# A change to a kernel

A Trainium2 kernel in raw Bass. Each change is traced through the code before it is run; then its result is given, and at the end why.

## The inputs

From the reference program:

~~~python
kernel_name = 'mk_xattn_ffn_d2_seqx_r4_2d2a1c'
~~~

The reference program's inputs, by name, type and shape:

~~~text
x: float32 [8, 256, 256]
ctx_1024: float32 [8, 256, 256]
L0_xattn_igate_w: float32 [8, 768]
L0_xattn_igate_b: float32 [8]
L0_xattn_fgate_w: float32 [8, 768]
L0_xattn_fgate_b: float32 [8]
L0_xattn_norm_w: float32 [256]
L0_ffn_Wg: float32 [256, 32]
L0_ffn_W1: float32 [32, 256, 128]
L0_ffn_W2: float32 [32, 128, 256]
L0_ffn_W3: float32 [32, 256, 128]
L0_ffn_Ws1: float32 [256, 256]
L0_ffn_Ws2: float32 [256, 256]
L0_ffn_Ws3: float32 [256, 256]
L1_xattn_pe: float32 [512, 64]
L1_xattn_W_in: float32 [256, 256]
L1_xattn_b_in: float32 [256]
L1_xattn_g_ln: float32 [256]
L1_xattn_beta_ln: float32 [256]
L1_xattn_Wp1: float32 [64, 320]
L1_xattn_bp1: float32 [320]
L1_xattn_Wp2: float32 [320, 256]
L1_xattn_bp2: float32 [256]
L1_xattn_a: float32 [1]
L1_xattn_g1: float32 [256]
L1_xattn_be1: float32 [256]
L1_xattn_W1a: float32 [256, 512]
L1_xattn_b1a: float32 [512]
L1_xattn_W1b: float32 [512, 256]
L1_xattn_b1b: float32 [256]
L1_xattn_g2: float32 [256]
L1_xattn_be2: float32 [256]
L1_xattn_W2a: float32 [256, 512]
L1_xattn_b2a: float32 [512]
L1_xattn_W2b: float32 [512, 256]
L1_xattn_b2b: float32 [256]
L1_ffn_w_router: float32 [256, 8]
L1_ffn_w_gating: float32 [256, 8]
L1_ffn_w_gate: float32 [8, 256, 1024]
L1_ffn_w_up: float32 [8, 256, 1024]
L1_ffn_w_down: float32 [8, 1024, 256]
~~~

## The kernel

This version passes the check below. Parts that the changes do not touch are left out, as marked.

~~~python
import concourse.bass as bass
from concourse import mybir
from contextlib import ExitStack
F32 = mybir.dt.float32
F32R = mybir.dt.float32r
BF16 = mybir.dt.bfloat16
U32 = mybir.dt.uint32
I32 = mybir.dt.int32
ALU = mybir.AluOpType
ACT = mybir.ActivationFunctionType
AXX = mybir.AxisListType.X
P = 128
B, SEQ, D = 8, 256, 256
NT = B * SEQ // P
NH, DH = 8, 32
E0, TOPK = 32, 4
# ... lines 17 to 19 left out
BLK = 512
UW = 3 * BLK
EPS = 1e-5
ARENA = 212800 // 64 * 64
U_FA, U_FB, U_L1 = 1, 3, 5
N_L1 = 32
TILES = B * SEQ * TOPK // P + E0
PAIRS = TILES // 2
EW = 3 * D
RING = 6
# ... lines 30 to 38 left out
def build(nc, dram, out_d):
    ctx = ExitStack()
    with ctx:
# ... lines 42 to 45 left out
        def at(name, shape, dt=F32, off=None):
            n = 2 if dt == BF16 else 4
            for s in shape[1:]:
                n *= s
            n = (n + 63) // 64 * 64
            if off is None:
                off = top[0]
                top[0] += n
            start[name], end[name] = off, off + n
            return nc.alloc_sbuf_tensor_at(name, shape, dt, offset=off)
        x = at("x", [P, NT, D])
        dcw = at("dcw", [P, NT, D])
        ya = at("ya", [P, NT, D])
        xn = at("xn", [P, NT, D])
        xTH = at("xTH", [P, 2, NT * P], F32R)
        xTL = at("xTL", [P, 2, NT * P], F32R)
        wS = at("wS", [P, 2, UW])
        wH = at("wH", [P, 2, UW], F32R)
        wL = at("wL", [P, 2, UW], F32R)
# ... lines 65 to 90 left out
        tilen = at("tilen", [P, TILES])
        rt = at("rt", [P, 4, E0])
# ... lines 93 to 98 left out
        etf = at("etf", [1, 2, TILES])
        words = at("words", [1, PAIRS + 4], I32)
        ptab = at("ptab", [1, E0], I32)
# ... lines 102 to 105 left out
        wg0L = at("wg0L", [P, 2, E0], F32R)
# ... lines 107 to 124 left out
        eS = at("eS", [P, 3, EW])
# ... lines 126 to 128 left out
        kT = at("kT", [P, 2, NT * P], F32, start["xTL"])
        qM = at("qM", [P, 12, SEQ], F32, start["wS"])
        gateW = at("gateW", [P, 4, B, P], F32, start["wH"])
# ... lines 132 to 142 left out
        MHL = at("MHL", [P, 256], F32R, end["ones"])
        id2 = at("id2", [P, 64], F32, end["MHL"])
        hC = at("hC", [P, B, 512], F32, start["xn"])
# ... lines 146 to 151 stand in the diff
        bT = at("bT", [P, 2, D], F32R, start["bcv"])
        oT = at("oT", [P, P], F32R, start["tri"])
        bf = at("bf", [P, 2, D], F32R, start["sc1"])
# ... lines 155 to 159 left out
        scA = at("scA", [P, NT], F32, end["u8"])
        ofA = at("ofA", [P, NT], F32, end["scA"])
        scN = at("scN", [P, 3, NT], F32, end["ofA"])
        ofN = at("ofN", [P, 3, NT], F32, end["scN"])
        assert end["fH"] <= end["eS"] and end["fL0"] <= end["xn"] and end["ofN"] <= end["sc2"] and end["oT"] <= end["tri"]
        eHL = at("eHL", [P, RING, 2, EW], F32R, start["wS"])
        assert end["eHL"] <= end["wL"]
        eFlat = eHL[:, :, :, :].rearrange("p r a c -> p (r a c)")
        xl = at("xl", [P, 4, 2, D], F32, start["ya"])
# ... lines 169 to 173 left out
        cmpt = at("cmpt", [1, TILES, E0], F32, start["dcw"])
        upf = at("upf", [1, PAIRS + 4], F32, end["cmpt"])
        downf = at("downf", [1, PAIRS + 4], F32, end["upf"])
        downw = at("downw", [1, PAIRS + 4], I32, end["downf"])
        lgT = at("lgT", [E0, NT * P], F32, start["vext"])
        yg = at("yg", [P, 4, TOPK, D], F32, start["vext"])
        assert end["yg"] <= end["vext"]
        zn = at("zn", [P, B, 2, D], F32, start["ya"])
        Zs = at("Zs", [P, 2, 4, 512], F32, start["wS"])
        FZ = at("FZ", [P, 4, FT], F32, end["Zs"])
        sS = at("sS", [P, UW], F32, start["wH"] + 4 * UW)
# ... lines 185 to 201 left out
        assert end["FZ"] <= start["sS"] and end["sL"] <= end["wL"] and end["WG"] <= end["hH"]
# ... lines 203 to 205 left out
        def sem(name):
            return ctx.enter_context(nc.semaphore(name))
        x_loaded = sem("x_loaded")
# ... lines 209 to 214 stand in the diff
        out_stored = sem("out_stored")
        var_done = sem("var_done")
        std_done = sem("std_done")
# ... lines 218 to 265 left out
        xT_copied = sem("xT_copied")
        xT_high = sem("xT_high")
        xT_low = sem("xT_low")
# ... lines 269 to 275 left out
        counts_done = sem("counts_done")
        cw_done = sem("cw_done")
        bias_ready = sem("bias_ready")
# ... lines 279 to 284 stand in the diff
        counts_read = sem("counts_read")
        slots_done = sem("slots_done")
        table_done = sem("table_done")
# ... lines 288 to 305 left out
        tile_done = sem("tile_done")
        gathered = [sem(f"gathered{i}") for i in range(4)]
        combined = sem("combined")
        w_high = sem("w_high")
        w_low = sem("w_low")
        up_done = sem("up_done")
# ... lines 312 to 329 left out
        def f32(ap):
            return ap.bitcast(F32)
        def blocks(t, slot, plain):
            v = t[:, slot, :].rearrange("p (a c) -> p a c", c=BLK)
            return v[:, 0:3:2, :] if plain else v
        @block.sync
        def _(sp):
            xv = dram["x"].rearrange("b (h p) d -> p (b h) d", p=P)
            cv = dram["ctx"].rearrange("b (h p) d -> p (b h) d", p=P)
            sp.dma_start(ident[:, :], dram["ident"]).then_inc(const_loaded, 16)
            sp.dma_start(x[:, :, :], xv).then_inc(x_loaded, 16)
            sp.dma_start(cx[:, :, :], cv).then_inc(ctx_loaded, 16)
            for t, n in ((gwt, "gw"), (gbias, "gbias"), (maskT, "maskT"), (bcv, "bcv"), (cols, "cols"), (iot, "iot"), (tilen, "tilen"),
                         (tri, "tri"), (wg0, "wg0"), (wg1, "wg1"), (alog, "alog"), (nl, "nl")):
                sp.dma_start(t[tuple(slice(None) for _ in t.shape)], dram[n]).then_inc(const_loaded, 16)
            def load(u, slot, src, plain=False):
                wait(sp, w_low, u - 1)
                sp.dma_start(blocks(wS, slot, plain), src.rearrange("p (a c) -> p a c", c=BLK)).then_inc(stage_loaded[slot], 16)
            sp.wait_ge(zero_done, 1)
            zv = xs_d.rearrange("(a p c) d -> a p (c d)", p=P, c=UW // D)
            for a in range(TILES * D // UW):
                sp.dma_start(zv[a], qM[:, 6:12, :].rearrange("p i c -> p (i c)")).then_inc(zeros_stored, 16)
            sp.wait_ge(gates_done, 1)
            sp.wait_ge(vext_done, 1)
            for t, n in ((FZ, "fz"), (FW, "fw"), (Win, "win"), (peT, "pet"), (Wp1, "wp1"), (Wp2, "wp2")):
                sp.dma_start(t[tuple(slice(None) for _ in t.shape)], dram[n]).then_inc(conv_loaded, 16)
            sp.wait_ge(pv_done, B * NH)
            sp.dma_start(GI[:, :, :], dram["gi"]).then_inc(inverse_loaded, 16)
            sp.wait_ge(zlin_done, B)
# ... lines 359 to 370 stand in the diff
            ov = out_d.rearrange("b (h p) d -> p (b h) d", p=P)
            for g in range(4):
                sp.wait_ge(evac_done, 4 * (M_L1 + 4 * N_L1) - 16 + 4 * (g + 1))
                sp.dma_start(ov[:, 4 * g:4 * g + 4, :], x[:, 4 * g:4 * g + 4, :]).then_inc(out_stored, 16)
            sp.wait_ge(out_stored, 64)
        @block.vector
        def _(dve):
            steps = [0]
            def link(ins):
                steps[0] += 1
                ins.then_inc(dve_step, 1)
                dve.wait_ge(dve_step, steps[0])
            lns = [0]
            def layernorm(src, dst, counted=False, between=None):
# ... lines 385 to 399 left out
                for n in range(NT):
                    dve.tensor_scalar(dst[:, n, :], src[:, n, :], mv[:, n, 0:1], rs[:, n:n + 1],
                                      ALU.subtract, ALU.mult).then_inc(norm_done, 1)
# ... lines 403 to 441 left out
            dve.tensor_copy(sel[:, :, :], id2[:, :].unsqueeze(2).to_broadcast([P, 64, P])).then_inc(sel_done, 1)
# ... lines 443 to 514 left out
            def split_gates():
# ... lines 516 to 518 left out
                dve.tensor_tensor(wg1L[:, :, :], wg1[:, :, :], f32(wg1H[:, :, :]), ALU.subtract).then_inc(gate_split, 1)
# ... lines 520 to 556 left out
            dve.tensor_tensor(sc0[:, :, :], lg, bc(m1, E0), ALU.subtract).then_inc(shifted_done, 1)
# ... lines 558 to 568 left out
            io = iot[:, :].unsqueeze(1).to_broadcast([P, NT, E0])
            link(dve.tensor_tensor(sc1[:, :, :], io, bc(ixf[:, :, 0], E0), ALU.is_equal))
            for k in range(1, TOPK):
                link(dve.tensor_tensor(sc2[:, :, :], io, bc(ixf[:, :, k], E0), ALU.is_equal))
# ... lines 573 to 579 left out
            link(dve.tensor_tensor(rt[:, 0, :], sc2[:, NT - 1, :], tot[:, NT - 1, :], ALU.add))
            dve.tensor_tensor(sc2[:, :, :], ps[:, 6, :].rearrange("p (n e) -> p n e", n=NT), sc2[:, :, :], ALU.add).then_inc(counts_read, 1)
            dve.wait_ge(counts_read, 1)
            link(dve.tensor_scalar(rt[:, 0, :], rt[:, 0, :], float(CAP), None, ALU.min))
            link(dve.tensor_scalar(cmp8[:, 0, :], tilen[:, 0:8], float(P), None, ALU.mult))
            link(dve.tensor_copy(cmp8[:, 1:E0, :], cmp8[:, 0:1, :].to_broadcast([P, E0 - 1, 8])))
            link(dve.tensor_tensor(cmp8[:, :, :], rt[:, 0, :].unsqueeze(2).to_broadcast([P, E0, 8]), cmp8[:, :, :], ALU.is_gt))
            link(dve.tensor_reduce(rt[:, 1, :], cmp8[:, :, :], AXX, ALU.add))
            link(dve.memset(rt[:, 0, :], 1.0))
            link(dve.tensor_tensor_scan(rt[:, 2, :], rt[:, 0, :], rt[:, 1, :], 0.0, ALU.mult, ALU.add))
            link(dve.tensor_tensor(rt[:, 3, :], rt[:, 2, :], rt[:, 1, :], ALU.subtract))
            link(dve.tensor_scalar(rt[:, 3, :], rt[:, 3, :], float(P), None, ALU.mult))
            link(dve.tensor_scalar(sc3[:, :, :], sc2[:, :, :], float(CAP), FAR, ALU.is_ge, ALU.mult))
            link(dve.tensor_tensor(sc2[:, :, :], sc2[:, :, :], sc3[:, :, :], ALU.add))
            link(dve.tensor_tensor(sc2[:, :, :], sc2[:, :, :], rt[:, 3:4, :].to_broadcast([P, NT, E0]), ALU.add))
            for k in range(TOPK):
                link(dve.tensor_tensor(sc1[:, :, :], io, bc(ixf[:, :, k], E0), ALU.is_equal))
                link(dve.tensor_tensor(sc1[:, :, :], sc1[:, :, :], sc2[:, :, :], ALU.mult))
                link(dve.tensor_reduce(slk[:, :, k], sc1[:, :, :], AXX, ALU.add))
                dve.tensor_copy(idS[:, :, k], slk[:, :, k]).then_inc(slots_done, 1)
            link(dve.tensor_scalar(okk[:, :, :], slk[:, :, :], 0.5 * FAR, None, ALU.is_lt))
# ... lines 601 to 639 stand in the diff
                fh = n % 2
                z = Zs[0:FT, n % 2, :, :].rearrange("p a (b d) -> p a b d", b=2)
                m = tv[0:FT, :, :].rearrange("p a (b d) -> p a b d", b=2)
                def w(first, step):
                    return WG[0:FT, 2 * first + fh:8:2 * step, :].unsqueeze(2).to_broadcast([FT, 4 // step, 2, D])
# ... lines 645 to 647 left out
                link(dve.tensor_tensor(tv[0:FT, 0::2, :], tv[0:FT, 0::2, :], tv[0:FT, 1::2, :], ALU.subtract))
# ... lines 649 to 655 left out
            def tile_low(q, b):
                dve.wait_ge(tT_high, q + 1)
                wait(dve, tU_done, q - 1)
                dve.tensor_tensor(hL[:, b, :], ps[:, b, :], f32(hH[:, b, :]), ALU.subtract).then_inc(tT_low, 1)
# ... lines 660 to 664 left out
            def hidden_low(q, b):
                dve.wait_ge(tH_high, q + 1)
                wait(dve, tile_done, pairs_done(q - 1))
                dve.tensor_tensor(rhL[:, b, :, :], ps[:, 4 + b, 0:D].rearrange("p (t c) -> p t c", t=2), f32(rhH[:, b, :, :]),
                                  ALU.subtract).then_inc(tH_low, 1)
            def tile_out(q, b, ring, stored):
                dve.wait_ge(tile_done, pairs_done(q + 1))
# ... lines 672 to 697 left out
            def combine(n):
                dve.wait_ge(gathered[n % 4], 64 * (n // 4 + 1))
                for k in range(TOPK):
                    last = dve.scalar_tensor_tensor(x[:, n, :], yg[:, n % 4, k, :], wk[:, n, k:k + 1], x[:, n, :], ALU.mult, ALU.add)
                    if k < TOPK - 1:
                        link(last)
                last.then_inc(combined, 1)
# ... lines 705 to 712 left out
            def scales(kind, src, g):
# ... lines 714 to 720 left out
                if kind == "A":
# ... lines 722 to 725 left out
                    dve.tensor_copy(scA[:, r], y8[:, 0:4])
                    dve.tensor_tensor(scN[:, j, r], y8[:, 0:4], y8[:, 4:8], ALU.mult)
                    link(dve.scalar_tensor_tensor(ofA[:, r], mv[:, r, 0], -1.0, y8[:, 0:4], ALU.mult, ALU.mult))
                    dve.tensor_tensor(ofN[:, j, r], ofA[:, r], y8[:, 4:8], ALU.mult).then_inc(scaled[kind], 1)
# ... lines 730 to 734 left out
            def turned_low(kind, g):
                for c in range(2):
                    dve.wait_ge(xT_copied, 8 + 2 * turn(kind, g) + c + 1)
                    src = ps[:, 2 + c, :] if kind == "L" else tF[:, c, :]
                    dve.tensor_tensor(xTL[:, c, g * 512:(g + 1) * 512], src, f32(xTH[:, c, g * 512:(g + 1) * 512]),
                                      ALU.subtract).then_inc(xT_low, 1)
            def ffn_low(kind, g, c):
                n = FIRST + 4 * BLOCKS.index((kind, g)) + c
                dve.wait_ge(silu_done, n + 1)
                dve.tensor_tensor(hL[:, n % 2, :], hF[:, n % 2, :], f32(hH[:, n % 2, :]), ALU.subtract).then_inc(h_low, 1)
            def block_out(kind, g):
                pos = BLOCKS.index((kind, g))
# ... lines 747 to 753 stand in the diff
                    acc = ps[:, 4 + 2 * (pos % 2) + t // 2, (t % 2) * D:(t % 2 + 1) * D]
                    dve.tensor_tensor(dst[:, 4 * g + t, :], acc, dst[:, 4 * g + t, :], ALU.add).then_inc(evac_done, 1)
                dve.wait_ge(evac_done, 4 * (M_FA + pos + 1))
                if kind == "A":
                    t = ya[:, 4 * g:4 * g + 4, :]
                    dve.tensor_tensor(t, t, dcw[:, 4 * g:4 * g + 4, :], ALU.mult).then_inc(block_added, 1)
                    dve.wait_ge(block_added, g + 1)
                    scales("B", ya, g)
# ... lines 762 to 764 left out
            link(dve.tensor_tensor(bh[:, :, :], bcv[:, 0:2, :], f32(bf[:, :, :]), ALU.subtract))
            link(dve.tensor_scalar(bh[:, :, :], bh[:, :, :], ident[:, 1:2], None, ALU.mult))
            link(dve.scalar_tensor_tensor(bT[:, :, :], f32(bf[:, :, :]), ident[:, 0:1], bh[:, :, :], ALU.mult, ALU.add))
            dve.tensor_tensor(oT[:, :], ident[:, 0:1].to_broadcast([P, P]), ident[:, 1:2].to_broadcast([P, P]), ALU.add).then_inc(bias_ready, 1)
            dve.wait_ge(bias_ready, 1)
            for n in range(4):
# ... lines 771 to 791 stand in the diff
                if g >= 1:
# ... lines 793 to 806 stand in the diff
            turned_low("B", 3)
            turned_low("L", 2)
            for c in range(4):
                ffn_low("B", 3, c)
# ... lines 811 to 814 left out
            smb = sm[:, :, :].unsqueeze(3).to_broadcast([P, NT, 2, E1])
            dve.wait_ge(logits_done, 2)
            link(dve.tensor_reduce(sm[:, :, :], l1, AXX, ALU.max))
            link(dve.tensor_tensor(s1, l1, smb, ALU.subtract))
            dve.tensor_scalar(s1[:, :, 1, :], s1[:, :, 1, :], 10.0, None, ALU.mult).then_inc(shifted_done, 1)
            dve.wait_ge(exp_done, 2)
            link(dve.tensor_reduce(sm[:, :, :], s1, AXX, ALU.add))
# ... lines 822 to 824 left out
            link(dve.tensor_reduce(sm2[:, :], sc1[:, :, 0:8], AXX, ALU.add))
# ... lines 826 to 831 left out
            def expert_step(it, local):
                n, b = it * 16 + (8 * U_L1 + local), local % 2
# ... lines 834 to 839 left out
            def expert_low(it, local):
                n, b = it * 16 + (8 * U_L1 + local), local % 2
                dve.wait_ge(h_high, n + 1 - PLAIN)
                dve.tensor_tensor(hL[:, b, :], hF[:, b, :], f32(hH[:, b, :]), ALU.subtract).then_inc(h_low, 1)
            def mixed(it, pair, half):
                m = it * 8 + (M_L1 + pair)
                dve.wait_ge(down_done, it * 16 + (8 * U_L1 + 2 * pair + 2))
# ... lines 847 to 866 left out
        def _(act):
# ... lines 868 to 876 left out
            def mix_copy(j, dst):
                act.wait_ge(mixT_done, j + 1)
                act.activation(dst, ps[:, j % 4, :], ACT.Identity).then_inc(mixT_copied, 1)
# ... lines 880 to 886 left out
            act.activation(rg[:, :], ps[:, 4, 0:256], ACT.Identity, bias=gbias[:, :]).then_inc(gates_copied, 1)
# ... lines 888 to 890 left out
            act.activation(r3[64:, :], r2[64:, :], ACT.Ln, bias=1.0).then_inc(softplus_done, 1)
            act.wait_ge(logf_done, 1)
            act.activation(rF[0:64, :], rF[64:, :], ACT.Copy).then_inc(logf_moved, 1)
# ... lines 894 to 902 left out
            for i in range(B * NH):
# ... lines 904 to 906 left out
                act.activation(Dm[:, i % 2, 256:384], ps[:, 2 + i % 2, 256:384], ACT.Exp, bias=aT[:, 1, i:i + 1]).then_inc(decay_done, 1)
# ... lines 908 to 913 left out
            act.activation(rstd[:, :, :, :], rstd[:, :, :, :], ACT.Exp, scale=-0.5).then_inc(head_rstd, 1)
            act.activation(ea[:, :], alog[:, :], ACT.Exp).then_inc(window_done, 1)
            act.wait_ge(window_done, 1)
            act.activation(wnd[:, :], nl[:, :], ACT.Exp, scale=ea[:, :]).then_inc(window_done, 1)
# ... lines 918 to 923 left out
            act.activation(ea[:, :], alog[:, :], ACT.Copy).then_inc(window_done, 1)
            act.wait_ge(filtF_done, 1)
            act.activation(WF[0:FT, :, :].rearrange("p e d -> p (e d)"), ps[0:FT, 0:4, :].rearrange("p a c -> p (a c)"),
                           ACT.Copy).then_inc(filtF_copied, 1)
            for g in range(4):
                deviation_group(g)
            def transposed(r, gain=None, offset=None, groups=range(4)):
                for j in range(2 * groups[0], 2 * groups[-1] + 2):
# ... lines 932 to 937 left out
                    else:
                        last = act.activation(tF[:, c, :], ps[:, j % 4, :], ACT.Identity,
                                              scale=cols[:, gain + c:gain + c + 1], bias=cols[:, offset + c:offset + c + 1])
                    last.then_inc(xT_copied, 1)
            def copy_logits(q, width):
                for g in range(4):
                    act.wait_ge(logitsT_done, 4 * q + g + 1)
                    act.activation(lgT[0:width, g * 512:(g + 1) * 512], ps[0:width, 4 + g, :], ACT.Copy).then_inc(logitsT_copied, 1)
            def split_high(u, slot, loaded, plain=False):
                act.wait_ge(stage_loaded[slot], loaded)
                wait(act, down_done, (u - 1) * 8)
                act.activation(blocks(wH, slot, plain), blocks(wS, slot, plain), ACT.Copy).then_inc(w_high, 1)
            def silu(n, b, muls):
                wait(act, mul_done, n - 1 - muls)
                act.wait_ge(up_done, n + 1)
# ... lines 953 to 958 left out
            act.wait_ge(stage_loaded[0], 16)
            act.activation(sH[:, :], sS[:, :], ACT.Copy).then_inc(w_high, 1)
            for i in range(8):
                silu(i, i % 2, 0)
            def inverse_copy(q):
                for h in range(2):
                    act.wait_ge(inv_done, 2 * (q + 1))
                    act.activation(dcw[:, 4 * q + h:4 * q + 4:2, :], ps[:, 4 + 2 * (q % 2) + h, :].rearrange("p (b d) -> p b d", b=2),
                                   ACT.Copy).then_inc(inv_copied, 1)
            def spectrum_copy(n):
                act.wait_ge(zF_done, n + 1)
                wait(act, prod_dve, n - 1)
                act.activation(Zs[0:FT, n % 2, :, :], ps[0:FT, 0:4, :], ACT.Copy).then_inc(zF_copied, 1)
            act.wait_ge(table_done, 1)
# ... lines 973 to 976 left out
            act.activation(WG[0:FT, :, :], WF[0:FT, :, :], ACT.Copy).then_inc(filter_moved, 1)
# ... lines 978 to 994 left out
            def tile_high(q, b):
                act.wait_ge(tT_done, q + 1)
                wait(act, tU_done, q - 1)
                act.activation(hH[:, b, :], ps[:, b, :], ACT.Copy).then_inc(tT_high, 1)
# ... lines 999 to 1002 left out
            def hidden_high(q, b):
                act.wait_ge(tHT_done, q + 1)
                wait(act, tile_done, pairs_done(q - 1))
                act.activation(rhH[:, b, :, :], ps[:, 4 + b, 0:D].rearrange("p (t c) -> p t c", t=2), ACT.Copy).then_inc(tH_high, 1)
# ... lines 1007 to 1009 left out
            act.wait_ge(table_done, 1)
# ... lines 1011 to 1028 left out
            with act.Fori(1, PAIRS // 4 - 1) as it:
                body(it)
            body(PAIRS // 4 - 1, last=True)
            store_pair(PAIRS - 2, 2)
            store_pair(PAIRS - 1, 3)
            def normalise(kind, g):
                src, dst = {"A": (x, xnA), "B": (ya, xnB), "L": (x, xnL)}[kind]
                j = "ABL".index(kind)
                act.wait_ge(scaled[kind], g + 1)
                if g:
# ... lines 1039 to 1048 stand in the diff
                for c in range(2):
                    act.wait_ge(xT_done, 8 + 2 * i + c + 1)
                    high = xTH[:, c, g * 512:(g + 1) * 512]
                    if kind == "L":
                        act.activation(high, ps[:, 2 + c, :], ACT.Identity).then_inc(xT_copied, 1)
                    else:
                        gain, offset = (0, 2) if kind == "A" else (4, 6)
                        scale, bias = cols[:, gain + c:gain + c + 1], cols[:, offset + c:offset + c + 1]
                        act.wait_ge(xT_low, 8 + 2 * older[-1] + c + 1 if older else 8)
                        act.activation(tF[:, c, :], ps[:, 2 + c, :], ACT.Identity, scale=scale, bias=bias)
                        act.activation(high, ps[:, 2 + c, :], ACT.Identity, scale=scale, bias=bias).then_inc(xT_copied, 1)
            def ffn_silu(kind, g, c):
                n = FIRST + 4 * BLOCKS.index((kind, g)) + c
                col = (8 if kind == "A" else 12) + c
                act.wait_ge(up_done, n + 1)
                wait_low(act, n - 1)
# ... lines 1065 to 1078 stand in the diff
                if g >= 1:
                    turned("B", g - 1)
                ffn_silu("A", g, 2)
# ... lines 1082 to 1087 stand in the diff
                normalise("B", g)
                if g >= 1:
                    ffn_silu("B", g - 1, 2)
# ... lines 1091 to 1106 stand in the diff
            act.wait_ge(shifted_done, 2)
            s1 = sc0[:, :, 0:16]
            act.activation(s1, s1, ACT.Exp).then_inc(exp_done, 1)
            def experts(it, last):
# ... lines 1111 to 1119 stand in the diff
        @block.gpsimd
        def _(pool):
            steps = [0]
            def link(ins):
                steps[0] += 1
                ins.then_inc(pool_step, 1)
                pool.wait_ge(pool_step, steps[0])
# ... lines 1127 to 1147 left out
            pool.wait_ge(zeros_stored, 16 * (TILES * D // UW))
            def rows_of(ap):
                return ap.rearrange("p s h -> p (s h)").unsqueeze(2).to_broadcast([P, 2 * NH, DH])
            mask_queries(range(10))
            for b in range(B):
# ... lines 1153 to 1155 left out
                pool.tensor_tensor(hc, hN[:, b % 2, :].rearrange("p (g d) -> p g d", d=DH), rows_of(mean[:, b % 2, :, :]),
                                   ALU.subtract).then_inc(head_centred, 1)
# ... lines 1158 to 1165 left out
            def low_parts(r, groups=range(4)):
                for j in range(2 * groups[0], 2 * groups[-1] + 2):
                    g, c = j // 2, j % 2
                    pool.wait_ge(xT_high, 8 * r + j + 1)
                    pool.tensor_tensor(xTL[:, c, g * 512:(g + 1) * 512], tF[:, j % 2, :],
                                       f32(xTH[:, c, g * 512:(g + 1) * 512]), ALU.subtract).then_inc(xT_low, 1)
            def add_bias(r, which, g):
                pool.wait_ge(norm_done, NT * (r + 1) + 4 * g + 4)
                t = ya[:, 4 * g:4 * g + 4, :]
                pool.tensor_tensor(t, t, bcv[:, which:which + 1, :].to_broadcast([P, 4, D]), ALU.add).then_inc(bias_added, 1)
            def split_low(u, slot, plain=False):
                pool.wait_ge(w_high, u + 1)
                pool.tensor_tensor(blocks(wL, slot, plain), blocks(wS, slot, plain), f32(blocks(wH, slot, plain)),
                                   ALU.subtract).then_inc(w_low, 1)
            def low(n, b):
                pool.wait_ge(h_high, n + 1)
                pool.tensor_tensor(hL[:, b, :], hF[:, b, :], f32(hH[:, b, :]), ALU.subtract).then_inc(h_low, 1)
            def split_expert(e):
                high, low_ = eHL[:, SLOT[e % RING], 0, :], eHL[:, SLOT[e % RING], 1, :]
                if e >= RING:
                    pool.wait_ge(tile_done, pool.value_load(ptab[0:1, e - RING:e - RING + 1], min_val=1, max_val=TILES + 1))
                pool.wait_ge(estage_loaded[e % 3], e // 3 * 16 + 16)
                pool.tensor_tensor(high, eS[:, e % 3, :], zcol[:, :].to_broadcast([P, EW]), ALU.add).then_inc(ew_high, 1)
                pool.wait_ge(ew_high, e + 1)
                pool.tensor_tensor(low_, eS[:, e % 3, :], f32(high), ALU.subtract).then_inc(ew_ready, 1)
            low_parts(0)
            pool.wait_ge(w_high, 1)
            pool.tensor_tensor(sL[:, :], sS[:, :], f32(sH[:, :]), ALU.subtract).then_inc(w_low, 1)
            pool.wait_ge(zeros_stored, 16 * (TILES * D // UW))
            def scatter(count):
                for _ in range(count):
# ... lines 1197 to 1199 left out
                    pool.indirect_dma_start(xs_d, bass.IndirectOffsetOnAxis(ap=idS[:, n, k:k + 1], axis=0), xn[:, n, :], None,
                                            bounds_check=TILES * P - 1, oob_is_err=False).then_inc(scattered, 16)
# ... lines 1202 to 1204 left out
            pool.wait_ge(table_done, 1)
            pool.wait_ge(evac_done, 4 * M_FA)
            for e in range(E0):
                if e == 3:
# ... lines 1209 to 1214 stand in the diff
            def gather(n):
                wait(pool, combined, n - 3)
                for k in range(TOPK):
                    pool.indirect_dma_start(yg[:, n % 4, k, :], None, ys_d, bass.IndirectOffsetOnAxis(ap=idG[:, n, k:k + 1], axis=0),
                                            bounds_check=TILES * P - 1, oob_is_err=False).then_inc(gathered[n % 4], 16)
            def add_residual(g):
                pool.wait_ge(block_added, g + 1)
                t = x[:, 4 * g:4 * g + 4, :]
                pool.tensor_tensor(t, t, ya[:, 4 * g:4 * g + 4, :], ALU.add).then_inc(residual_added, 1)
            def second_low(i):
                pool.wait_ge(w_high, 4 + i)
# ... lines 1226 to 1233 stand in the diff
                second_low(i)
            for g in range(4):
                if g:
# ... lines 1237 to 1241 left out
            split_low(U_L1, 1)
            def experts(it, last):
                split_low(it * 2 + (U_L1 + 1), 0)
                if not last:
                    split_low(it * 2 + (U_L1 + 2), 1)
# ... lines 1247 to 1250 left out
        def _(pe):
# ... lines 1252 to 1362 left out
            def up(n, local, u, slot, muls):
                g, c, b = local % 8 // 2, local % 2, local % 2
                if local % 8 == 0:
                    pe.wait_ge(w_low, u + 1)
# ... lines 1367 to 1377 left out
                last.then_inc(up_done, 1)
# ... lines 1379 to 1465 left out
            def tile_down(q, b, v):
# ... lines 1467 to 1469 left out
                for t in range(2):
# ... lines 1471 to 1474 left out
                    last.then_inc(tile_done, 1)
# ... lines 1476 to 1480 left out
            pe.sem_inc(tile_done, 1)
# ... lines 1482 to 1499 left out
            def turn(kind, g):
                i = TURNS.index((kind, g))
                src = {"A": xnA, "B": xnB, "L": xnL}[kind]
                pe.wait_ge(normed[kind], 4 * g + 4)
# ... lines 1504 to 1510 left out
            def ffn_up(kind, g, c):
                n = FIRST + 4 * BLOCKS.index((kind, g)) + c
                if c == 0:
                    pe.wait_ge(xT_low, 8 + 2 * TURNS.index((kind, g)) + 2)
                    pe.wait_ge(w_low, 3 if kind == "A" else 5)
# ... lines 1516 to 1526 left out
                last.then_inc(up_done, 1)
# ... lines 1528 to 1547 left out
            pe.wait_ge(tM_done, PAIRS)
            pe.wait_ge(tH_low, PAIRS)
            pe.wait_ge(tY_done, PAIRS)
# ... lines 1551 to 1607 left out
def constants(np):
# ... lines 1609 to 1627 left out
    return {"ident": np.eye(P).astype(f), "fz": forward(p).astype(f), "fw": fw.astype(f), "gi": gfull.astype(f),
            "maskT": mask, "tri": tri, "nl": nl.astype(f), "iot": np.tile(np.arange(E0), (P, 1)).astype(f),
            "tilen": np.tile(np.arange(TILES), (P, 1)).astype(f)}
def kernel(**inputs):
# ... lines 1632 to 1636 left out
    I = {k: np.asarray(v) for k, v in inputs.items()}
# ... lines 1638 to 1641 left out
    A = constants(np)
# ... lines 1643 to 1674 left out
    A = {k: np.ascontiguousarray(v) for k, v in A.items()}
    dram = {k: nc.dram_tensor("in_" + k, v.shape, mybir.dt.from_np(v.dtype), kind="ExternalInput").ap() for k, v in A.items()}
# ... lines 1677 to 1680 left out
~~~

## The check

Each version is built for the chip and then run in the instruction-level simulator with its race detector on. The run must end, and the outputs must be finite and agree with the reference within bounds. A version can fail by a data race, a semaphore race, a deadlock, NaN or inf, wrong values, a read of memory that it has not written, or a refusal by the build. The simulator fills memory that was never written with NaN and refuses most reads of bytes that still belong to an earlier tile.

## Change 1, to the kernel above

~~~diff
--- before.py
+++ after.py
@@ -146,6 +146,7 @@
         xnA = at("xnA", [P, 4, D], F32, start["xn"])
         xnB = at("xnB", [P, 4, D], F32, end["xnA"])
         xnL = at("xnL", [P, 4, D], F32, end["xnB"])
+        rawA = at("rawA", [P, 2, 2, BLK], F32, start["xTL"])
         fH = at("fH", [P, 2, 2, BLK], F32R, start["eS"])
         fL0 = at("fL0", [P, 2, BLK], F32R, end["xnL"])
         fL1 = at("fL1", [P, 2, BLK], F32R, start["sg"])
@@ -209,6 +210,7 @@
         ctx_loaded = sem("ctx_loaded")
         const_loaded = sem("const_loaded")
         conv_loaded = sem("conv_loaded")
+        first_loaded = sem("first_loaded")
         inverse_loaded = sem("inverse_loaded")
         filter_moved = sem("filter_moved")
         stage_loaded = [sem("stage0_loaded"), sem("stage1_loaded")]
@@ -279,6 +281,7 @@
         scaled = {k: sem("scaled" + k) for k in "ABL"}
         normed = {k: sem("normed" + k) for k in "ABL"}
         block_added = sem("block_added")
+        rows_made = sem("rows_made")
         residual_added = sem("residual_added")
         xs_d = nc.dram_tensor("slots_in", (TILES * P, D), F32, kind="Internal").ap()
         ys_d = nc.dram_tensor("slots_out", (TILES * P, D), F32, kind="Internal").ap()
@@ -359,12 +362,15 @@
             sp.dma_start(sS[:, :], dram["w0"][0]).then_inc(stage_loaded[0], 16)
             sp.wait_ge(zeros_stored, 16 * (TILES * D // UW))
             sp.wait_ge(filter_moved, 1)
+            sp.wait_ge(up_done, 8)
+            for i in range(2):
+                sp.dma_start(rawA[:, i, :, :], dram["wab"][i].rearrange("p (a c) -> p a c", c=BLK)).then_inc(first_loaded, 16)
             for e in range(E0):
                 wait(sp, ew_ready, e - 2)
                 sp.dma_start(eS[:, e % 3, :], dram["wr"][e]).then_inc(estage_loaded[e % 3], 16)
             sp.wait_ge(tile_done, TILES + 1)
-            for i in range(4):
-                load(U_FA + i, (U_FA + i) % 2, dram["wab"][i], plain=True)
+            for i in range(2):
+                sp.dma_start(blocks(wS, 1 - i, True), dram["wab"][2 + i].rearrange("p (a c) -> p a c", c=BLK)).then_inc(stage_loaded[1 - i], 16)
             with sp.Fori(0, N_L1 // 2) as it:
                 load(it * 2 + U_L1, 1, dram["w1"][bass.ds(it * 2, 1)].rearrange("a p c -> (a p) c"))
                 load(it * 2 + U_L1 + 1, 0, dram["w1"][bass.ds(it * 2 + 1, 1)].rearrange("a p c -> (a p) c"))
@@ -601,39 +607,47 @@
             dve.tensor_tensor(wk[:, :, :], mx8[:, :, 0:TOPK], okk[:, :, :], ALU.mult)
             link(dve.tensor_tensor(slk[:, :, :], slk[:, :, :], okk[:, :, :], ALU.mult))
             dve.tensor_copy(idG[:, :, :], slk[:, :, :]).then_inc(slots_done, 1)
-            link(dve.tensor_tensor(cmpt[:, :, :], rt[0:1, 2:3, :].to_broadcast([1, TILES, E0]),
-                                   tilen[0:1, :].unsqueeze(2).to_broadcast([1, TILES, E0]), ALU.is_le))
-            link(dve.tensor_reduce(etf[:, 0, :], cmpt[:, :, :], AXX, ALU.add))
-            link(dve.tensor_scalar(etf[:, 0, :], etf[:, 0, :], float(E0 - 1), None, ALU.min))
-            sixths = cmpt[:, :, 0:5]
-            link(dve.tensor_scalar(rt[0:1, 0, 0:5], tilen[0:1, 0:5], float(RING), float(RING), ALU.mult, ALU.add))
-            link(dve.tensor_tensor(sixths, etf[:, 0, :].unsqueeze(2).to_broadcast([1, TILES, 5]),
-                                   rt[0:1, 0:1, 0:5].to_broadcast([1, TILES, 5]), ALU.is_ge))
-            link(dve.tensor_reduce(etf[:, 1, :], sixths, AXX, ALU.add))
-            link(dve.scalar_tensor_tensor(etf[:, 1, :], etf[:, 1, :], -float(RING), etf[:, 0, :], ALU.mult, ALU.add))
-            back = cmpt[:, :, 5]
-            link(dve.tensor_scalar(back, etf[:, 1, :], 3.0, -6.0, ALU.is_ge, ALU.mult))
-            link(dve.tensor_tensor(etf[:, 1, :], etf[:, 1, :], back, ALU.add))
-            link(dve.tensor_scalar(etf[:, 1, :], etf[:, 1, :], 3.0, float(2 * EW // 256), ALU.add, ALU.mult))
-            link(dve.scalar_tensor_tensor(etf[:, 1, 0:PAIRS], etf[:, 1, 1::2], 32.0, etf[:, 1, 0::2], ALU.mult, ALU.add))
-            link(dve.memset(upf[:, :], 0.0))
-            link(dve.memset(downf[:, :], 0.0))
-            link(dve.tensor_scalar(upf[:, 3:3 + PAIRS], etf[:, 0, 1::2], 1.0, None, ALU.add))
-            link(dve.scalar_tensor_tensor(upf[:, 3:3 + PAIRS], etf[:, 1, 0:PAIRS], 256.0, upf[:, 3:3 + PAIRS], ALU.mult, ALU.add))
-            link(dve.tensor_copy(downf[:, 5:4 + PAIRS], etf[:, 1, 0:PAIRS - 1]))
-            link(dve.tensor_copy(downf[:, 0:1], etf[:, 1, PAIRS - 1:PAIRS]))
-            link(dve.tensor_copy(words[:, :], upf[:, :]))
-            link(dve.tensor_copy(downw[:, :], downf[:, :]))
-            link(dve.tensor_scalar(downw[:, :], downw[:, :], 18, None, ALU.logical_shift_left))
-            link(dve.tensor_scalar(rt[0:1, 3, :], rt[0:1, 2, :], 1.0, None, ALU.add))
-            dve.tensor_copy(ptab[:, :], rt[0:1, 3, :])
-            dve.tensor_tensor(words[:, :], words[:, :], downw[:, :], ALU.bitwise_or).then_inc(table_done, 1)
+            def table(part):
+                if part == 0:
+                    link(dve.tensor_tensor(cmpt[:, :, :], rt[0:1, 2:3, :].to_broadcast([1, TILES, E0]),
+                                           tilen[0:1, :].unsqueeze(2).to_broadcast([1, TILES, E0]), ALU.is_le))
+                if part == 1:
+                    link(dve.tensor_reduce(etf[:, 0, :], cmpt[:, :, :], AXX, ALU.add))
+                if part == 2:
+                    link(dve.tensor_scalar(etf[:, 0, :], etf[:, 0, :], float(E0 - 1), None, ALU.min))
+                    sixths = cmpt[:, :, 0:5]
+                    link(dve.tensor_scalar(rt[0:1, 0, 0:5], tilen[0:1, 0:5], float(RING), float(RING), ALU.mult, ALU.add))
+                    link(dve.tensor_tensor(sixths, etf[:, 0, :].unsqueeze(2).to_broadcast([1, TILES, 5]),
+                                           rt[0:1, 0:1, 0:5].to_broadcast([1, TILES, 5]), ALU.is_ge))
+                    link(dve.tensor_reduce(etf[:, 1, :], sixths, AXX, ALU.add))
+                    link(dve.scalar_tensor_tensor(etf[:, 1, :], etf[:, 1, :], -float(RING), etf[:, 0, :], ALU.mult, ALU.add))
+                if part == 3:
+                    back = cmpt[:, :, 5]
+                    link(dve.tensor_scalar(back, etf[:, 1, :], 3.0, -6.0, ALU.is_ge, ALU.mult))
+                    link(dve.tensor_tensor(etf[:, 1, :], etf[:, 1, :], back, ALU.add))
+                    link(dve.tensor_scalar(etf[:, 1, :], etf[:, 1, :], 3.0, float(2 * EW // 256), ALU.add, ALU.mult))
+                    link(dve.scalar_tensor_tensor(etf[:, 1, 0:PAIRS], etf[:, 1, 1::2], 32.0, etf[:, 1, 0::2], ALU.mult, ALU.add))
+                    link(dve.memset(upf[:, :], 0.0))
+                if part == 4:
+                    link(dve.memset(downf[:, :], 0.0))
+                    link(dve.tensor_scalar(upf[:, 3:3 + PAIRS], etf[:, 0, 1::2], 1.0, None, ALU.add))
+                    link(dve.scalar_tensor_tensor(upf[:, 3:3 + PAIRS], etf[:, 1, 0:PAIRS], 256.0, upf[:, 3:3 + PAIRS], ALU.mult, ALU.add))
+                    link(dve.tensor_copy(downf[:, 5:4 + PAIRS], etf[:, 1, 0:PAIRS - 1]))
+                    link(dve.tensor_copy(downf[:, 0:1], etf[:, 1, PAIRS - 1:PAIRS]))
+                    link(dve.tensor_copy(words[:, :], upf[:, :]))
+                    link(dve.tensor_copy(downw[:, :], downf[:, :]))
+                if part == 5:
+                    link(dve.tensor_scalar(downw[:, :], downw[:, :], 18, None, ALU.logical_shift_left))
+                    link(dve.tensor_scalar(rt[0:1, 3, :], rt[0:1, 2, :], 1.0, None, ALU.add))
+                    dve.tensor_copy(ptab[:, :], rt[0:1, 3, :])
+                    dve.tensor_tensor(words[:, :], words[:, :], downw[:, :], ALU.bitwise_or).then_inc(table_done, 1)
             for i in range(8):
                 step(i, i % 2, 0)
                 dve.wait_ge(h_high, i + 1)
                 dve.tensor_tensor(hL[:, i % 2, :], hF[:, i % 2, :], f32(hH[:, i % 2, :]), ALU.subtract).then_inc(shared_low, 1)
                 if i in (2, 4, 6):
                     evacuate(i // 2 - 1, i - 1, i // 2 - 1, (i // 2 - 1) % 2, x, None)
+                table(i)
             evacuate(3, 7, 3, 1, x, None)
             dve.wait_ge(filter_moved, 1)
             for n in range(8):
@@ -747,7 +761,7 @@
                 dst = ya if kind == "A" else x
                 dve.wait_ge(down_done, FIRST + 4 * pos + 4)
                 if kind == "A":
-                    dve.wait_ge(normed["A"], 4 * g + 4)
+                    dve.wait_ge(rows_made, 4 * g + 4)
                 else:
                     dve.wait_ge(residual_added, g + 1)
                 for t in range(4):
@@ -771,21 +785,24 @@
                 combine(n)
             dve.wait_ge(combined, 4)
             scales("A", x, 0)
+            dve.wait_ge(w_low, 3)
             turned_low("A", 0)
             for g in range(4):
                 later = [4 * g + 4 + t for t in range(4)] if g < 3 else []
-                if later:
-                    combine(later[0])
+                for n in later[0:2]:
+                    combine(n)
                 ffn_low("A", g, 0)
                 ffn_low("A", g, 1)
                 if g >= 1:
                     turned_low("B", g - 1)
-                if later:
-                    combine(later[1])
+                for n in later[2:3]:
+                    combine(n)
                 ffn_low("A", g, 2)
                 if g >= 2:
                     turned_low("L", g - 2)
                 ffn_low("A", g, 3)
+                for n in later[3:4]:
+                    combine(n)
                 if g >= 1:
                     ffn_low("B", g - 1, 0)
                 block_out("A", g)
@@ -793,14 +810,10 @@
                     ffn_low("B", g - 1, 1)
                     ffn_low("B", g - 1, 2)
                 if later:
-                    combine(later[2])
-                if g >= 1:
-                    ffn_low("B", g - 1, 3)
-                if later:
-                    combine(later[3])
                     dve.wait_ge(combined, 4 * g + 8)
                     scales("A", x, g + 1)
                 if g >= 1:
+                    ffn_low("B", g - 1, 3)
                     block_out("B", g - 1)
                 if later:
                     turned_low("A", g + 1)
@@ -1039,10 +1052,11 @@
                     act.wait_ge(xT_done, 8 + 2 * TURNS.index((kind, g - 1)) + 2)
                 for t in range(4):
                     n = 4 * g + t
-                    if kind == "A":
-                        act.activation(ya[:, n, :], x[:, n, :], ACT.Identity, scale=scA[:, n:n + 1], bias=ofA[:, n:n + 1])
                     act.activation(dst[:, t, :], src[:, n, :], ACT.Identity, scale=scN[:, j, n:n + 1],
                                    bias=ofN[:, j, n:n + 1]).then_inc(normed[kind], 1)
+            def residual_rows(g):
+                for n in range(4 * g, 4 * g + 4):
+                    act.activation(ya[:, n, :], x[:, n, :], ACT.Identity, scale=scA[:, n:n + 1], bias=ofA[:, n:n + 1]).then_inc(rows_made, 1)
             def turned(kind, g):
                 i = TURNS.index((kind, g))
                 older = [q for q in range(i) if TURNS[q][0] != "L"]
@@ -1065,14 +1079,13 @@
                 act.activation(hF[:, n % 2, :], ps[:, n % 2, :], ACT.Silu, bias=cols[:, col:col + 1])
                 act.wait_ge(down_done, n - 1)
                 act.activation(hH[:, n % 2, :], ps[:, n % 2, :], ACT.Silu, bias=cols[:, col:col + 1]).then_inc(silu_done, 1)
+            act.wait_ge(first_loaded, 32)
+            act.wait_ge(tile_done, TILES + 1)
             for i in range(2):
-                act.wait_ge(stage_loaded[1 - i], 16 + 16 * i)
-                act.activation(blocks(wH, 1 - i, True), blocks(wS, 1 - i, True), ACT.Copy).then_inc(w_high, 1)
-            for i in range(2):
-                act.wait_ge(stage_loaded[1 - i], 32 + 16 * i)
-                act.activation(fH[:, i, :, :], blocks(wS, 1 - i, True), ACT.Copy).then_inc(w_high, 1)
+                act.activation(blocks(wH, 1 - i, True), rawA[:, i, :, :], ACT.Copy).then_inc(w_high, 1)
             normalise("A", 0)
             turned("A", 0)
+            residual_rows(0)
             for g in range(4):
                 ffn_silu("A", g, 0)
                 ffn_silu("A", g, 1)
@@ -1082,6 +1095,10 @@
                 if g >= 2:
                     turned("L", g - 2)
                 ffn_silu("A", g, 3)
+                if g == 0:
+                    for i in range(2):
+                        act.wait_ge(stage_loaded[1 - i], 16 + 16 * i)
+                        act.activation(fH[:, i, :, :], blocks(wS, 1 - i, True), ACT.Copy).then_inc(w_high, 1)
                 if g >= 1:
                     ffn_silu("B", g - 1, 0)
                     ffn_silu("B", g - 1, 1)
@@ -1091,16 +1108,16 @@
                     ffn_silu("B", g - 1, 3)
                 if g < 3:
                     normalise("A", g + 1)
+                    turned("A", g + 1)
+                    residual_rows(g + 1)
                 if g >= 1:
                     normalise("L", g - 1)
-                if g < 3:
-                    turned("A", g + 1)
             turned("B", 3)
             turned("L", 2)
             for c in range(4):
                 ffn_silu("B", 3, c)
                 if c == 1:
-                    split_high(U_L1, 1, 16 * (U_L1 // 2 + 1))
+                    split_high(U_L1, 1, 16 * (U_L1 // 2))
             normalise("L", 3)
             turned("L", 3)
             copy_logits(1, 16)
@@ -1111,9 +1128,9 @@
                 for local in range(16):
                     silu(it * 16 + (8 * U_L1 + local), local % 2, PLAIN)
                     if local == 2:
-                        split_high(it * 2 + (U_L1 + 1), 0, it * 16 + 16 * (U_L1 // 2 + 2))
+                        split_high(it * 2 + (U_L1 + 1), 0, it * 16 + 16 * (U_L1 // 2 + 1))
                     if local == 10 and not last:
-                        split_high(it * 2 + (U_L1 + 2), 1, it * 16 + 16 * (U_L1 // 2 + 2))
+                        split_high(it * 2 + (U_L1 + 2), 1, it * 16 + 16 * (U_L1 // 2 + 1))
             with act.Fori(0, N_L1 // 2 - 1) as it:
                 experts(it, False)
             experts(N_L1 // 2 - 1, True)
@@ -1209,6 +1226,9 @@
                     pool.wait_ge(prod_dve, 8)
                     pool.wait_ge(zF_done, 8)
                 split_expert(e)
+            for i in range(2):
+                pool.wait_ge(w_high, 2 + i)
+                pool.tensor_tensor(blocks(wL, 1 - i, True), rawA[:, i, :, :], f32(blocks(wH, 1 - i, True)), ALU.subtract).then_inc(w_low, 1)
             pool.wait_ge(slots_done, TOPK + 1)
             for i in range(4):
                 pool.wait_ge(tile_stored[i], PAIRS // 4 * 16)
@@ -1226,8 +1246,6 @@
                 pool.tensor_tensor((fL0, fL1)[i][:, :, :], blocks(wS, 1 - i, True), f32(fH[:, i, :, :]), ALU.subtract).then_inc(w_low, 1)
             for n in range(4):
                 gather(n)
-            split_low(1, 1, True)
-            split_low(2, 0, True)
             for n in range(4, 8):
                 gather(n)
             for i in range(2):
~~~

### Trace

1. Hunks in order.
 - `rawA`: [P,2,2,512] F32, 8192 bytes, over the first half of `xTL` (16384 bytes). No arena growth.
 - New semaphores `first_loaded` and `rows_made`.
 - SP: loads `wab[0..1]` into `rawA` after `up_done` 8. After the tiles, `wab[2..3]` go to `wS` slots 1 and 0.
 - DVE: the table chain is cut into `table(0..5)` inside the shared loop. `block_out("A")` waits `rows_made`. A `w_low` 3 wait precedes `turned_low("A", 0)`. The combines move.
 - ACT: `residual_rows` is split from `normalise`. `wH` is made from `rawA`, `fH` is made later, `turned("A", g+1)` precedes `normalise("L", g-1)`, and stage thresholds drop by 16.
 - Pool: `wL` comes from `rawA` after `split_expert`. Two `split_low` calls go.

2. Shapes. `blocks(wH, 1 - i, True)` picks 0 and 2 of three 512-blocks, giving [P,2,512]. `rawA[:, i, :, :]` is the same, and so is the DRAM view of one `wab` entry. The operands are SBUF tensors on ACT and Pool, with no PSUM operand on Pool, and F32R outputs as before. Legal.

3. Does the DMA into `rawA` overwrite a live `xTL`? Writers were `low_parts(0)` on Pool; the shared ups consume it. SP waits `up_done, 8`, and the shared loop has exactly 8 (`for i in range(8)`, `local % 8 // 2` covers all four groups). The Trainium skill states that matmuls start and complete in program order, so earlier PE reads of `xTL` are complete too. `kT` shares the bytes but is used only before `low_parts(0)`. Some alias declarations (132–142, 155–159, 169–173, 185–201) are left out, so a further tile over `xTL` cannot be excluded from them; no printed alias lives there in that interval.

4. Next writer of those bytes: `turned_low("A", 0)` writes `xTL[:, 0, 0:512]` (bytes 0–2047, inside `rawA`) and `xTL[:, 1, 0:512]` (bytes 8192–10239, outside). Are the `rawA` reads over? Pool's shared `sL` raises `w_low` to 1, and the two new subtractions raise it to 2 and 3. Each waits `w_high, 2 + i`, hence follows the ACT copy. `dve.wait_ge(w_low, 3)` closes it for ACT and Pool readers, and the later groups follow in DVE order.

5. Is `rawA` loaded before use? ACT waits `first_loaded, 32`. Two DMAs at 16 each give 32, so only the full sum passes, as the Trainium skill requires for completion.

6. `wH` and `wL` lie in the expert ring `eHL`. ACT waits `tile_done, TILES + 1` before writing `wH`, and Pool inherits that through `w_high`. SP waits the same count before `wS`. The removed `w_low` 2 and 3 waits in `load` protected the reuse of `wS` by `wab[2..3]`; `wab[0..1]` no longer pass through `wS`, so nothing is left to protect.

7. Stage counts. Slot 0: `sS` 16, `wab[3]` 32, u=6 48, u=8 64. Slot 1: `wab[2]` 16, u=5 32, u=7 48. ACT waits for `fH`: slot 1 at 16, slot 0 at 32. `split_high(5, 1, 32)`: right. In `experts`, it=0: u=6 waits 16·3=48 and u=7 waits 48: right. A middle trip, it=7: u=20 is the ninth slot-0 load after 16, which totals 32+16·8=160, and the wait is 7·16+48=160. The last trip, it=15: u=36 gives 32+16·16=288, and the wait is 15·16+48=288.

8. `w_high`: shared 1, `wH` 2 and 3, `fH` 4 and 5. `w_low`: 1, 2, 3, then `second_low` 4 and 5. PE wants 3 for A and 5 for B. SP's u=5 load waits `w_low` 4, so slot 1 of `wS` has been read by both ACT and Pool; u=6 waits 5. Consistent.

9. Can late `fH` stall everything? In g=0, ACT reaches it after `ffn_silu("A", 0, 3)`. That needs downs, which need DVE `ffn_low`. DVE first runs `combine(4)` and `combine(5)`. Pool issues gathers 0–3, then 4–7, before `second_low(0)`; gather 7 needs `combined` 4, made before `scales("A", x, 0)`. Combines 6 and 7 are therefore also served. DVE's `w_low` 3 wait comes after `scales("A", x, 0)`, and Pool's new subtractions need only ACT's `w_high` and lie before the gathers. No cycle. The B blocks start at g=1, after `fH`.

10. For g=1, combines 8–11 now all precede `block_out("A", 1)`; formerly 10 and 11 followed it. Would Pool block on `block_added` 2 before gathers 10 and 11? The lines holding the later gathers (1237–1241) are left out. If all four are issued before `add_residual(1)`, there is no cycle; gathers 8–11 need `combined` 5 to 8, met in g=0. A gather placed behind `add_residual(1)` would deadlock. The printed lines do not show such a placement.

11. `residual_rows(g)`: it writes `ya` and reads `x` and `scA`. `scA` was signalled by `scaled`, which `normalise("A", g)` waited for. The next writer of those `x` rows is `add_residual(g)`, after `block_added`, which is after `block_out("A", g)`, which waits `rows_made, 4 * g + 4`. That gives 4, 8, 12, 16 against four increments per group. The adds read `ya` under the same wait. The race on `x` closes.

12. ACT order: `turned("A", g+1)` now precedes `normalise("L", g-1)`. It needs PE's turn, with `normed["A"]` just made, and the `xT_low` of the older turn, B g-1, whose `turned_low` DVE ran early in g. The relative order of turns is unchanged, so the `TURNS` indices hold. DVE runs `scales("A", x, g+1)` before `ffn_low("B", g-1, 3)`, and ACT does `ffn_silu("B", g-1, 3)` before `normalise("A", g+1)`; neither waits backwards.

13. Table parts: parts 0 to 5 run in the old order, all linked; i=6 and 7 do nothing. `cmpt` is local to `dcw`, which ACT writes only after `table_done`; `sixths` and `back` are defined in the parts using them. `evacuate` targets `x`. `table_done` now comes at i=5. ACT waits it after its eight silus, and Pool after the `sL` split and the scatters, so the shared loop does not hang on it through either. PE's wait is not printed. SP's `up_done` 8 is implied anyway by `filter_moved`, which ACT raises after `silu(7)`.

14. `fH` over `eS`: Pool's last `eS` reads precede its `w_low` work. ACT's `fH` write in g=0 follows `up_done` of A blocks, which PE gates on `w_low` 3, so the order is now explicit. `fL0` and `fL1` are written after gathers 4–7, as before.

15. Weighing: every printed count and overlap closes. The riskiest access is the DMA into `rawA` with its reuse by `turned_low("A", 0)`, closed by `sp.wait_ge(up_done, 8)` and `dve.wait_ge(w_low, 3)`. The remaining doubts are unseen aliases over `xTL` and the Pool gather order of step 10. A pass is forecast.

Verdict before the run: it passes the check (chance of passing: 80 in 100).

### Result

The version passed the check. It also gave the right result on a Trainium2 chip.

## Why change 1 passed

A near version failed with a data race:

~~~text
RaceCondition: Single-core race (core 0)
WRITE(xTL_54) without proper synchronization with prior op READ(rawA_141) which is Pool instruction #261, but this WRITE is only synchronized with Pool instructions through #260.
Prior Instruction I-5331 :  PL TensorTensor wait:S[w_high]>=2 out=[dt.float32r@wL_57_set+1536:[[3072, 128], [1024, 2], [1, 512]]] in=[dt.float32@rawA_141_set:[[2048, 128], [1, 1024]], dt.float32@wH_56_set+1536:[[3072, 128], [1024, 2], [1, 512]]] op=AluOpType.subtract  update:S[w_low]++1
[cut]
~~~

From that version to this one:

~~~diff
--- before.py
+++ after.py
@@ -786,4 +786,5 @@
             dve.wait_ge(combined, 4)
             scales("A", x, 0)
+            dve.wait_ge(w_low, 3)
             turned_low("A", 0)
             for g in range(4):
~~~

The riskiest place is the overlay of `rawA` on `xTL`. `rawA` starts at `start["xTL"]` and fills 8192 of its 16384 bytes per partition. `turned_low("A", 0)` on DVE writes `xTL[:, c, g * 512:(g + 1) * 512]`; with c=0 this is bytes 0 to 2047. Pool's first new subtraction (i=0) reads `rawA[:, 0, :, :]`, bytes 0 to 4095.

DVE's other wait there, `xT_copied`, comes from ACT. It orders ACT's own reads of `rawA`, made earlier on that engine, but says nothing of Pool.

`dve.wait_ge(w_low, 3)` closes this. `sL` makes `w_low` 1, and the two subtractions make it 2 and 3.

The near version lacks only that line. Its message names the pair: a write to `xTL_54` against Pool instruction #261, I-5331, which waits `S[w_high]>=2`, reads `rawA_141` and updates `w_low`. The write was ordered only through #260. The rule, from that message, is that an overlaid write must be ordered after the other engine's read.

At the other end, the loads into `rawA` come after `sp.wait_ge(up_done, 8)`. `filter_moved`, which ACT raises after its eight `silu` calls, also implies that count. A version without the `up_done` wait: not run.

The trace in hindsight. The forecast was right. Step 4 decided it: it found the overlap at bytes 0 to 2047, counted `w_low` to 3 and named the closing wait, which is the exact line the near version lacks.

One step is false. Step 13 says of the table parts "all linked". The last two operations, `dve.tensor_copy(ptab[:, :], rt[0:1, 3, :])` and the `bitwise_or` into `words`, are not linked; the second increments `table_done`. Both stood so before the change.

Steps 3 and 10 rested on left-out lines: other aliases over `xTL`, and the place of the later gathers against `add_residual`. The pass settles both for the simulator: no race and no deadlock was found. Step 13 also left PE's wait on the table open; the run ended.

To carry over. When a staging buffer is laid over an older tile, count the waits of the tile's next writer against every engine that reads the staging bytes; a wait on one reader's semaphore does not cover a second reader that the first had not waited for, directly or through another engine.
